# A change to a kernel

A Trainium2 kernel in Tile for eight cores. Each change is traced through the code before it is run; then its result is given, and at the end why.

## The inputs

From the reference program:

~~~python
kernel_name = 'mk_metaformer_d1_conv_nhwc256_r2_f0bee3'
~~~

The reference program's inputs, by name, type and shape, before any split over the cores:

~~~text
x: bfloat16 [4, 56, 56, 128]
L0_conv_w_reduce: bfloat16 [128, 32]
L0_conv_gamma: bfloat16 [32]
L0_conv_beta: bfloat16 [32]
L0_conv_mean: bfloat16 [32]
L0_conv_var: bfloat16 [32]
L0_conv_w_span: bfloat16 [32, 784]
L0_conv_b_span: bfloat16 [784]
L0_ffn_gate_w: bfloat16 [128, 8]
L0_ffn_gate_b: bfloat16 [8]
L0_ffn_W1: bfloat16 [8, 128, 256]
L0_ffn_b1: bfloat16 [8, 256]
L0_ffn_W2: bfloat16 [8, 256, 128]
L0_ffn_b2: bfloat16 [8, 128]
~~~

## The kernel

This version passes the check below. Lines that stand in the diff are not repeated here, as marked.

~~~python
# ... lines 1 to 3 stand in the diff
from concourse import mybir
BF = mybir.dt.bfloat16
F32 = mybir.dt.float32
# ... lines 7 to 25 stand in the diff
    x = ins["x"]
# ... lines 27 to 301 stand in the diff
~~~

## The check

Each version is built for the chip and then run in the instruction-level simulator with its race detector on. The run must end, and the outputs must be finite and agree with the reference within bounds. A version can fail by a data race, a semaphore race, a deadlock, NaN or inf, wrong values, a read of memory that it has not written, or a refusal by the build. The simulator fills memory that was never written with NaN and refuses most reads of bytes that still belong to an earlier tile. Tile gives a tile its slot at its first write; tiles of one tag take their slots in the order in which the code first writes them, while other ready work may be reordered; a deadlock over slots is found when the kernel is built.

## Change 1, to the kernel above

~~~diff
--- before.py
+++ after.py
@@ -1,3 +1,4 @@
+import ml_dtypes
 import numpy as np
 import concourse.bass as bass
 import concourse.tile as tile
@@ -7,19 +8,24 @@
 ALU = mybir.AluOpType
 ACT = mybir.ActivationFunctionType
 AX = mybir.AxisListType
+SW = 224
 def input_shard_spec():
     return {"x": (("core_a", "core_b"), None, None, None)}
 def _consts():
     eye = np.eye(128, dtype=np.float32)
-    sst = np.zeros((128, 208), np.float32)
-    mask = np.zeros((128, 64), np.float32)
-    for g in range(8):
-        for n in range(16):
-            sst[g * 16 + n, 96 + n] = 1.0
-            mask[g * 16 + n, g * 8:(g + 1) * 8] = 1.0
+    sst = np.zeros((128, 4, SW), np.float32)
+    mask = np.zeros((128, 16), np.float32)
+    one = np.ones((128, 1), np.float32)
+    one[0:32] = 0
+    one[64:96] = 0
+    for qd in range(4):
+        for j in range(2):
+            for n in range(16):
+                p = qd * 32 + j * 16 + n
+                sst[p, qd, 96 + n] = 1.0
+                mask[p, j * 8:(j + 1) * 8] = 1.0
     w8 = np.tile(np.arange(8, 0, -1, dtype=np.float32)[None, :], (128, 4))
-    ex = np.full((128, 32), np.e, np.float32)
-    return np.concatenate([eye, sst, mask, w8, ex], axis=1)
+    return np.concatenate([eye, sst.reshape(128, -1), mask, w8, one], axis=1).astype(ml_dtypes.bfloat16)
 def kernel(tc, ins, outs):
     nc = tc.nc
     out = outs[0]
@@ -27,275 +33,307 @@
     names = {k.replace("L0_conv_", "").replace("L0_ffn_", ""): v for k, v in ins.items()}
     pid = nc.partition_id()
     half = pid % 2
-    cst = nc.inline_tensor(_consts())
-    NB = 98
+    cst_np = _consts()
+    cst = nc.inline_tensor(cst_np)
+    zer = nc.inline_tensor(np.zeros((1, 14336), ml_dtypes.bfloat16))
+    CH = [(0, 4), (4, 4), (8, 4), (12, 2)]
+    HALVES = [(0, 8), (8, 6)]
     with tc.sbuf_pool(name="const", bufs=1) as cp, tc.sbuf_pool(name="big", bufs=1) as bp, \
             tc.tile_pool(name="dram", bufs=1, space=bass.MemoryType.DRAM) as dp, \
-            tc.sbuf_pool(name="wk", bufs=2) as wk:
-        D = dp.tile([16, 9, 16, 128], BF, name="D")
-        xt = bp.tile([112, 16, 128], BF, name="xt")
+            tc.sbuf_pool(name="wk", bufs=2) as wk, \
+            tc.psum_pool(name="psg", bufs=2) as psg, tc.psum_pool(name="psh", bufs=2) as psh, \
+            tc.psum_pool(name="psm", bufs=2) as psm:
+        D = dp.tile([16, 9 * 2048], BF, name="D")
+        F = dp.tile([8, 28, 56, 128], BF, name="F")
+        xt = bp.tile([112, 14, 128], BF, name="xt")
+        hx = bp.tile([112, 2, 128], BF, name="hx")
         row0 = nc.snap(half * 28)
         hrow = nc.snap(28 - half * 4)
+        hb = nc.snap((8 - half * 8) * 2048 + 128)
         xi = x[0]
         for dx in range(4):
             (nc.sync, nc.scalar)[dx % 2].dma_start(
-                out=xt[dx:112:4, 0:14, :],
+                out=xt[dx:112:4, :, :],
                 in_=xi[bass.ds(row0, 28), :, :].rearrange("r (bx dx) c -> r dx bx c", dx=4)[:, dx, :, :])
-        for q in range(4):
-            nc.gpsimd.dma_start(out=xt[q * 28:q * 28 + 28, 14:16, :],
-                                in_=xi[bass.ds(hrow + q, 1), :, :].rearrange("o (b p) c -> (o p) b c", b=2))
-        mh = cp.tile([128, 16], F32, name="mh")
-        nc.gpsimd.memset(mh[:], -0.5)
-        def rsqrt(dst, var, eps, e):
-            nc.gpsimd.tensor_scalar(dst, var, eps, None, ALU.add)
-            nc.gpsimd.tensor_tensor(dst, dst, e, ALU.pow)
-        cf = cp.tile([128, 128 + 208 + 64 + 64], F32, name="cf")
+        nc.gpsimd.dma_start(out=hx[:].rearrange("p a c -> p (a c)"),
+                            in_=xi[bass.ds(hrow, 4), :, :].rearrange("r (w j) c -> (r w) (j c)", j=2))
+        cf = cp.tile([128, cst_np.shape[1]], BF, name="cf")
         nc.sync.dma_start(out=cf[:], in_=cst[:, :])
-        ident = cp.tile([128, 128], BF, name="ident")
-        sst = cp.tile([128, 208], BF, name="sst")
-        nc.gpsimd.tensor_copy(ident[:], cf[:, 0:128])
-        nc.gpsimd.tensor_copy(sst[:], cf[:, 128:336])
-        mask = cf[:, 336:400]
-        w8 = cf[:112, 400:432].rearrange("p (b e) -> p b e", e=8)
-        ecst = cf[:112, 432:464].rearrange("p (b e) -> p b e", e=8)
+        ident = cf[:, 0:128]
+        sst = cf[:, 128:128 + 4 * SW].rearrange("p (q s) -> p q s", q=4)
+        o_ = 128 + 4 * SW
+        mask = cf[:, o_:o_ + 16]
+        w8 = cf[:112, o_ + 16:o_ + 48].rearrange("p (b e) -> p b e", e=8)
+        onec = cf[:, o_ + 48:o_ + 49]
+        XI = bp.tile([128, 7, 16, 128], BF, name="XI")
+        XIf = XI[:].rearrange("p a b c -> p (a b c)")
+        nc.gpsimd.dma_start(out=D[:].rearrange("n (r f) -> n r f", r=9)[:, 0:9:8, :],
+                            in_=zer[0:1, 0:2048].unsqueeze(1).broadcast_to([16, 2, 2048]))
+        for w in (10, 11, 12):
+            nz = len(range(w, 128, 13))
+            nc.gpsimd.dma_start(out=XIf[w:128:13, :], in_=zer[0:1, :].broadcast_to([nz, 14336]))
+        wrs = cp.tile([128, 32], BF, name="wrs")
+        nc.scalar.dma_start(out=wrs[:], in_=names["w_reduce"][:, :])
         wr = cp.tile([128, 97], BF, name="wr")
         nc.gpsimd.memset(wr[:], 0.0)
-        bn = cp.tile([97, 4], BF, name="bn")
-        nc.gpsimd.memset(bn[:, 0:1], 0.0)
-        nc.gpsimd.memset(bn[:, 1:2], 1.0)
-        nc.gpsimd.memset(bn[:, 2:3], 0.0)
-        nc.gpsimd.memset(bn[:, 3:4], 1.0)
+        bnr = cp.tile([4, 97], BF, name="bnr")
+        nc.gpsimd.memset(bnr[:], 0.0)
         wsp = cp.tile([97, 784], BF, name="wsp")
+        nc.gpsimd.memset(wsp[:], 0.0)
+        eps = cp.tile([128, 2], F32, name="eps")
+        nc.gpsimd.memset(eps[:, 0:1], 1e-6)
+        nc.gpsimd.memset(eps[:, 1:2], 1e-3)
+        mh = cp.tile([128, 4], F32, name="mh")
+        nc.gpsimd.memset(mh[:], -0.5)
+        for i, k in enumerate(("gamma", "beta", "mean", "var")):
+            (nc.sync, nc.scalar)[i % 2].dma_start(out=bnr[i:i + 1, 0:32], in_=names[k][:].rearrange("(o p) -> o p", o=1))
+        for t in (0, 64):
+            nc.sync.dma_start(out=wsp[t:t + 32, :], in_=names["w_span"][:, :])
+            nc.scalar.dma_start(out=wsp[t + 32:t + 33, :], in_=names["b_span"][:].rearrange("(o f) -> o f", o=1))
         wpad = cp.tile([97, 16, 176], BF, name="wpad")
-        nc.gpsimd.memset(wpad[:], 0.0)
-        for t in (0, 64):
-            nc.sync.dma_start(out=wr[:, t:t + 32], in_=names["w_reduce"][:, :])
-            for i, k in enumerate(("gamma", "beta", "mean", "var")):
-                nc.scalar.dma_start(out=bn[t:t + 32, i:i + 1], in_=names[k][:].rearrange("(p o) -> p o", o=1))
-            nc.sync.dma_start(out=wsp[t:t + 32, :], in_=names["w_span"][:, :])
-            nc.sync.dma_start(out=wsp[t + 32:t + 33, :], in_=names["b_span"][:].rearrange("(o f) -> o f", o=1))
-        for t in (0, 64):
-            nc.vector.tensor_copy(
-                wpad[t:t + 33, :, 0:169].rearrange("p g (a b) -> p g a b", b=13)[:, :, 3:10, 3:10],
-                wsp[t:t + 33, :].rearrange("p (g i j) -> p g i j", i=7, j=7))
-        bns = cp.tile([97, 2], F32, name="bns")
-        tmp97 = cp.tile([97, 1], F32, name="tmp97")
-        rsqrt(tmp97[:], bn[:, 3:4], 1e-3, mh[0:97, 0:1])
-        nc.vector.tensor_tensor(bns[:, 0:1], tmp97[:], bn[:, 0:1], ALU.mult)
-        tmp98 = cp.tile([97, 1], F32, name="tmp98")
-        nc.vector.tensor_tensor(tmp98[:], bn[:, 2:3], bns[:, 0:1], ALU.mult)
-        nc.vector.tensor_tensor(bns[:, 1:2], bn[:, 1:2], tmp98[:], ALU.subtract)
-        w1 = cp.tile([128, 8, 256], BF, name="w1")
-        nc.sync.dma_start(out=w1[:], in_=names["W1"][:, :, :].rearrange("e c h -> c e h"))
-        w2 = cp.tile([128, 8, 2, 128], BF, name="w2")
-        nc.sync.dma_start(out=w2[:], in_=names["W2"][:, :, :].rearrange("e (a h) c -> h e a c", a=2))
-        gw = cp.tile([128, 8], BF, name="gw")
-        nc.sync.dma_start(out=gw[:], in_=names["gate_w"][:, :])
-        gb = cp.tile([112, 8], BF, name="gb")
-        nc.sync.dma_start(out=gb[:], in_=names["gate_b"][:].rearrange("(o e) -> o e", o=1).broadcast_to([112, 8]))
-        b1r = cp.tile([16, 128], BF, name="b1r")
-        nc.sync.dma_start(out=b1r[:], in_=names["b1"][:, :].rearrange("e (a h) -> (e a) h", a=2))
-        b2 = cp.tile([8, 128], BF, name="b2")
-        nc.sync.dma_start(out=b2[:], in_=names["b2"][:, :])
+        nc.gpsimd.memset(wpad[:].rearrange("p a b -> p (a b)").bitcast(F32), 0.0)
+        dum = cp.tile([1, 2], F32, name="dum")
+        nc.scalar.activation(dum[:, 0:1], eps[0:1, 0:1], ACT.Sqrt)
         st = bp.tile([112, 16, 6], F32, name="st")
         mv = bp.tile([112, 16, 2], F32, name="mv")
         rs = bp.tile([112, 16], F32, name="rs")
+        nb1 = bp.tile([112, 16], F32, name="nb1")
         xn = bp.tile([112, 16, 128], BF, name="xn")
+        hn = bp.tile([112, 2, 128], BF, name="hn")
+        nc.gpsimd.memset(xn[:, 0, :], 0.0)
+        nc.gpsimd.memset(xn[:, 15, :], 0.0)
         for i in range(16):
-            nc.vector.bn_stats(st[:, i, :], xt[:, i, :])
+            nc.vector.bn_stats(st[:, i, :], xt[:, i, :] if i < 14 else hx[:, i - 14, :])
             nc.vector.bn_aggr(mv[:, i, :], st[:, i, :])
-        rsqrt(rs[:], mv[:, :, 1], 1e-6, mh[0:112, :])
+        nc.scalar.activation(rs[:], mv[:, :, 1], ACT.Sqrt, bias=eps[0:112, 0:1])
+        nc.vector.reciprocal(rs[:], rs[:])
+        nc.vector.scalar_tensor_tensor(nb1[:], mv[:, :, 0], -1.0, rs[:], ALU.mult, ALU.mult)
         for i in range(16):
-            nc.vector.tensor_scalar(xn[:, i, :], xt[:, i, :], mv[:, i, 0:1], rs[:, i:i + 1], ALU.subtract, ALU.mult)
-        zt = bp.tile([128, 256], BF, name="zt")
-        nc.gpsimd.memset(zt[:], 0.0)
-        zb = nc.snap(half * 8)
-        hb = nc.snap(8 - half * 8)
-        nc.scalar.dma_start(out=D[:, :, 0, :].rearrange("p b c -> (p b) c"), in_=zt[:].rearrange("p (a c) -> p a c", a=2)[:, 0, :][0:128, :]) if False else None
-        for col in (0, 15):
-            nc.scalar.dma_start(out=D[:, 0:8, col, :], in_=zt[0:128, 0:128])
-            nc.scalar.dma_start(out=D[:, 8, col, :], in_=zt[0:16, 0:128])
-        nc.gpsimd.dma_start(out=D[:, bass.ds(zb, 1), 1:15, :].rearrange("p o b c -> p (o b) c"),
-                            in_=zt[0:112, 0:256])
-        for by in range(7):
-            (nc.sync, nc.scalar)[by % 2].dma_start(out=D[:, by + 1, 1:15, :], in_=xn[by * 16:(by + 1) * 16, 0:14, :])
-        for q in range(4):
-            for b in range(2):
-                nc.gpsimd.dma_start(
-                    out=D[4 * q:4 * q + 4, bass.ds(hb, 1), 1 + 7 * b:8 + 7 * b, :].rearrange("d o b c -> (o b) d c"),
-                    in_=xn[q * 28:q * 28 + 28, 14 + b, :])
-        XI = bp.tile([128, 7, 14, 128], BF, name="XI")
-        nc.gpsimd.memset(XI[:].rearrange("p a b c -> p (a b c)").bitcast(F32), 0.0)
+            src = xt[:, i, :] if i < 14 else hx[:, i - 14, :]
+            dst = xn[:, i + 1, :] if i < 14 else hn[:, i - 14, :]
+            if i % 8 in (2, 5):
+                nc.scalar.activation(dst, src, ACT.Identity, bias=nb1[:, i:i + 1], scale=rs[:, i:i + 1])
+            elif i >= 14 or i == 8:
+                nc.gpsimd.tensor_scalar(dst, src, mv[:, i, 0:1], rs[:, i:i + 1], ALU.subtract, ALU.mult)
+            else:
+                nc.vector.tensor_scalar(dst, src, mv[:, i, 0:1], rs[:, i:i + 1], ALU.subtract, ALU.mult)
+        nc.sync.dma_start(out=D[:].rearrange("n (r f) -> r n f", r=9)[1:8, :, :],
+                          in_=xn[:].rearrange("p b c -> p (b c)"))
+        for l in range(2):
+            for j in range(2):
+                (nc.sync, nc.scalar)[j].dma_start(
+                    out=D[:, bass.ds(hb, 14 * 128)].rearrange("(q d) (b c) -> q d b c", d=4, c=128)[:, 2 * l + j, :, :],
+                    in_=hn[l:112:2, j, :])
         k = 0
         for h in range(10):
             q, sh = (h + 1) % 4, (h + 1) // 4
-            for (w0, w1_) in ((0, 3), (3, 7), (7, 10)):
-                dx, sw = (w0 + 1) % 4, (w0 + 1) // 4
-                n = w1_ - w0
-                eng = (nc.sync, nc.scalar)[k % 2]
+            for sw, (w0, w1_) in enumerate(((0, 3), (3, 7), (7, 10))):
+                px, off = q * 4 + (w0 + 1) % 4, (sh * 16 + sw) * 128
+                (nc.sync, nc.gpsimd, nc.sync)[k % 3].dma_start(
+                    out=XIf[h * 13 + w0:h * 13 + w1_, 0:14080], in_=D[px:px + w1_ - w0, off:off + 14080])
                 k += 1
-                eng.dma_start(out=XI[h * 13 + w0:h * 13 + w1_, :, :, :],
-                              in_=D[q * 4 + dx:q * 4 + dx + n, sh:sh + 7, sw:sw + 14, :])
-        rall = bp.tile([97, 16, 7, 14], BF, name="rall")
-        with tc.psum_pool(name="ps0", bufs=1) as ps0:
-            pt = ps0.tile([128, 14, 128], BF, name="pt")
-            for i in range(14):
-                nc.tensor.transpose(pt[:, i, 0:112], xn[:, i, :], ident[0:112, 0:112])
-            xnT = bp.tile([128, 14, 112], BF, name="xnT")
-            nc.vector.tensor_copy(xnT[:], pt[:, :, 0:112])
-            pr = ps0.tile([97, 4, 512], F32, name="pr")
-            for b in range(4):
-                nb = 4 if b < 3 else 2
-                nc.tensor.matmul(pr[:, b, 0:nb * 112], lhsT=wr[:], rhs=xnT[:, 4 * b:4 * b + nb, :])
-                nc.scalar.activation(
-                    rall[:, :, :, 4 * b:4 * b + nb].rearrange("p n y x -> p x y n"),
-                    pr[:, b, 0:nb * 112].rearrange("p (x y n) -> p x y n", x=nb, y=7),
-                    ACT.Relu, bias=bns[:, 1:2], scale=bns[:, 0:1])
-            pb = ps0.tile([128, 16], BF, name="pb")
-            nc.tensor.transpose(pb[:], b1r[:], ident[0:16, 0:16])
-            b1c = cp.tile([128, 16], F32, name="b1c")
-            nc.vector.tensor_copy(b1c[:], pb[:])
-        B = bp.tile([128, NB, 2, 128], BF, name="B")
-        P = bp.tile([128, 2, 7, 14, 64], BF, name="P")
-        with tc.psum_pool(name="psb", bufs=2) as psb, tc.psum_pool(name="psm", bufs=2) as psm:
-            ev = 0
-            for o in range(2):
-                for mi in range(16):
-                    pg = psb.tile([128, 2, 512], F32, name="pg")
-                    for s in range(4):
-                        for t in range(2):
-                            m = mi * 8 + 4 * t + s
-                            g, px = o * 8 + m // 16, m % 16
-                            q, dx = px // 4, px % 4
-                            off = (3 - q) * 13 + 3 - dx
-                            nc.tensor.matmul(
-                                pg[:, t, 0:392].rearrange("p (b s) -> p b s", s=4)[:, :, s],
-                                lhsT=wpad[64 * t:64 * t + 33, g, off:off + 128],
-                                rhs=rall[64 * t:64 * t + 33, px, :, :].rearrange("p y x -> p (y x)"))
+        nc.gpsimd.tensor_copy(wr[:, 0:32], wrs[:])
+        nc.gpsimd.tensor_copy(wr[:, 64:96], wrs[:])
+        nc.gpsimd.tensor_copy(bnr[:, 64:96], bnr[:, 0:32])
+        pbn = psm.tile([97, 4], BF, name="pbn", tag="ms")
+        nc.tensor.transpose(pbn[:], bnr[:], ident[0:4, 0:4])
+        bns = cp.tile([97, 2], F32, name="bns")
+        tb = cp.tile([97, 2], F32, name="tb")
+        nc.scalar.activation(tb[:, 0:1], pbn[:, 3:4], ACT.Sqrt, bias=eps[0:97, 1:2])
+        nc.vector.reciprocal(tb[:, 0:1], tb[:, 0:1])
+        nc.vector.tensor_tensor(bns[:, 0:1], tb[:, 0:1], pbn[:, 0:1], ALU.mult)
+        nc.vector.tensor_tensor(tb[:, 1:2], bns[:, 0:1], pbn[:, 2:3], ALU.mult)
+        nc.vector.scalar_tensor_tensor(bns[:, 1:2], tb[:, 1:2], -1.0, pbn[:, 1:2], ALU.mult, ALU.add)
+        nc.vector.tensor_tensor(bns[:, 1:2], bns[:, 1:2], onec[0:97, :], ALU.add)
+        nc.vector.tensor_copy(
+            wpad[:, :, 0:169].rearrange("p g (a b) -> p g a b", b=13)[:, :, 3:10, 3:10],
+            wsp[:].rearrange("p (g i j) -> p g i j", i=7, j=7))
+        nc.scalar.activation(dum[:, 1:2], dum[:, 0:1], ACT.Gelu)
+        w1 = cp.tile([128, 8, 256], BF, name="w1")
+        nc.gpsimd.dma_start(out=w1[:], in_=names["W1"][:, :, :].rearrange("e c h -> c e h"))
+        w2 = cp.tile([128, 8, 2, 128], BF, name="w2")
+        nc.gpsimd.dma_start(out=w2[:], in_=names["W2"][:, :, :].rearrange("e (a h) c -> h e a c", a=2))
+        gw = cp.tile([128, 8], BF, name="gw")
+        nc.gpsimd.dma_start(out=gw[:], in_=names["gate_w"][:, :])
+        gb = cp.tile([112, 8], BF, name="gb")
+        nc.gpsimd.dma_start(out=gb[:], in_=names["gate_b"][:].rearrange("(o e) -> o e", o=1).broadcast_to([112, 8]))
+        b1r = cp.tile([16, 128], BF, name="b1r")
+        nc.gpsimd.dma_start(out=b1r[:], in_=names["b1"][:, :].rearrange("e (a h) -> (e a) h", a=2))
+        b2 = cp.tile([8, 128], BF, name="b2")
+        nc.gpsimd.dma_start(out=b2[:], in_=names["b2"][:, :])
+        rall = []
+        for hf, (b0, nbx) in enumerate(HALVES):
+            pt = psm.tile([128, 8, 128], BF, name="pt", tag="ms")
+            for i in range(nbx):
+                nc.tensor.transpose(pt[:, i, 0:112], xn[:, 1 + b0 + i, :], ident[0:112, 0:112])
+            xnT = bp.tile([128, 8, 112], BF, name=f"xnT{hf}")
+            nc.vector.tensor_copy(xnT[:, 0:nbx, :], pt[:, 0:nbx, 0:112])
+            pr = psg.tile([97, 2, 512], F32, name="pr", tag="pg")
+            hw = nbx // 2
+            for b in range(2):
+                nc.tensor.matmul(pr[:, b, 0:hw * 112], lhsT=wr[:], rhs=xnT[:, hw * b:hw * b + hw, :])
+            ra = bp.tile([97, 16, nbx * 7], BF, name=f"ra{hf}")
+            nc.scalar.activation(
+                ra[:].rearrange("p n (t k) -> p t k n", t=2),
+                pr[:, :, 0:hw * 112].rearrange("p t (k n) -> p t k n", n=16),
+                ACT.Relu, bias=bns[:, 1:2], scale=bns[:, 0:1])
+            rall.append(ra)
+        pb = psm.tile([128, 16], BF, name="pb", tag="ms")
+        nc.tensor.transpose(pb[:], b1r[:], ident[0:16, 0:16])
+        b1c = cp.tile([128, 16], F32, name="b1c")
+        nc.vector.tensor_copy(b1c[:], pb[:])
+        fin = bp.tile([112, 14, 128], BF, name="fin")
+        def bgen(hf):
+            nbx = HALVES[hf][1]
+            nblk = nbx * 7
+            B = bp.tile([128, nblk, 256], BF, name=f"B{hf}")
+            for g in range(16):
+                pg = psg.tile([128, 2, 512], F32, name="pg", tag="pg")
+                for s in range(8):
                     for t in range(2):
-                        dst = B[:, :, o, mi * 8 + 4 * t:mi * 8 + 4 * t + 4]
-                        src = pg[:, t, 0:392].rearrange("p (b s) -> p b s", s=4)
-                        if ev % 4 != 3:
-                            nc.scalar.activation(dst, src, ACT.Copy)
-                        else:
-                            nc.vector.tensor_copy(dst, src)
-                        ev += 1
-                for bx in range(14):
-                    pm = psm.tile([128, 7, 64], F32, name="pm")
-                    for by in range(7):
-                        blk = by * 14 + bx
-                        nc.tensor.matmul(pm[:, by, :], lhsT=B[:, blk, o, :], rhs=XI[:, by, bx, o * 64:(o + 1) * 64])
-                    nc.vector.tensor_tensor(P[:, o, :, bx, :], pm[:], mask.unsqueeze(1).broadcast_to([128, 7, 64]), ALU.mult)
-        fin = bp.tile([112, 14, 128], BF, name="fin")
-        with tc.psum_pool(name="pst", bufs=1) as pst, tc.psum_pool(name="psx", bufs=2) as psx, \
-                tc.psum_pool(name="psh", bufs=2) as psh, tc.psum_pool(name="psy", bufs=2) as psy, \
-                tc.psum_pool(name="psf", bufs=1) as psf:
-            for cb in range(4):
-                nb = 4 if cb < 3 else 2
-                bs = slice(4 * cb, 4 * cb + nb)
-                tp = pst.tile([112, 4, 128], F32, name="tp")
-                for o in range(2):
-                    oc = slice(o * 64, (o + 1) * 64)
-                    nc.tensor.matmul(tp[:, 0:nb, oc], lhsT=ident[0:112, 0:112], rhs=xt[:, bs, oc], start=True, stop=False)
-                    for by in range(7):
-                        nc.tensor.matmul(tp[:, 0:nb, oc], lhsT=sst[:, 96 - 16 * by:208 - 16 * by],
-                                         rhs=P[:, o, by, bs, :], start=False, stop=(by == 6))
-                ts = wk.tile([112, 4, 128], F32, name="ts")
-                nc.scalar.activation(ts[:, 0:nb, :], tp[:, 0:nb, :], ACT.Copy)
-                st2 = wk.tile([112, 4, 6], F32, name="st2")
-                mv2 = wk.tile([112, 4, 2], F32, name="mv2")
-                rs2 = wk.tile([112, 4], F32, name="rs2")
-                for i in range(nb):
-                    nc.vector.bn_stats(st2[:, i, :], ts[:, i, :])
-                    nc.vector.bn_aggr(mv2[:, i, :], st2[:, i, :])
-                rsqrt(rs2[:, 0:nb], mv2[:, 0:nb, 1], 1e-5, mh[0:112, 0:nb])
-                xn2 = wk.tile([112, 4, 128], BF, name="xn2")
-                for i in range(nb):
-                    nc.vector.tensor_scalar(xn2[:, i, :], ts[:, i, :], mv2[:, i, 0:1], rs2[:, i:i + 1], ALU.subtract, ALU.mult)
-                px_ = psx.tile([128, 4, 112], BF, name="px_", tag="px")
-                for i in range(nb):
-                    nc.tensor.transpose(px_[:, i, :], xn2[:, i, :], ident[0:112, 0:112])
-                xT = wk.tile([128, 4, 112], BF, name="xT")
-                nc.vector.tensor_copy(xT[:, 0:nb, :], px_[:, 0:nb, :])
-                pl = psx.tile([112, 4, 8], F32, name="pl", tag="px")
-                for i in range(nb):
-                    nc.tensor.matmul(pl[:, i, :], lhsT=xT[:, i, :], rhs=gw[:])
-                lg = wk.tile([112, 4, 8], F32, name="lg")
-                nc.vector.tensor_tensor(lg[:, 0:nb, :], pl[:, 0:nb, :], gb[:].unsqueeze(1).broadcast_to([112, nb, 8]), ALU.add)
-                m1 = wk.tile([112, 4], F32, name="m1")
-                nc.vector.tensor_reduce(m1[:, 0:nb], lg[:, 0:nb, :], AX.X, ALU.max)
-                d = wk.tile([112, 4, 8], F32, name="d")
-                bc = lambda t_: t_[:, 0:nb].unsqueeze(2).broadcast_to([112, nb, 8])
-                nc.vector.tensor_tensor(d[:, 0:nb, :], lg[:, 0:nb, :], bc(m1), ALU.subtract)
-                E_ = wk.tile([112, 4, 8], F32, name="E_")
-                nc.gpsimd.tensor_tensor(E_[:, 0:nb, :], ecst[:, 0:nb, :], d[:, 0:nb, :], ALU.pow)
-                sm = wk.tile([112, 4], F32, name="sm")
-                nc.vector.tensor_reduce(sm[:, 0:nb], E_[:, 0:nb, :], AX.X, ALU.add)
-                rc = wk.tile([112, 4], F32, name="rc")
-                nc.vector.reciprocal(rc[:, 0:nb], sm[:, 0:nb])
-                def first_max(src, thr, nm):
-                    eq = wk.tile([112, 4, 8], F32, name="eq" + nm)
-                    nc.vector.tensor_tensor(eq[:, 0:nb, :], src[:, 0:nb, :], thr, ALU.is_ge)
-                    sc = wk.tile([112, 4, 8], F32, name="sc" + nm)
-                    nc.vector.tensor_tensor(sc[:, 0:nb, :], eq[:, 0:nb, :], w8[:, 0:nb, :], ALU.mult)
-                    mx = wk.tile([112, 4], F32, name="mx" + nm)
-                    nc.vector.tensor_reduce(mx[:, 0:nb], sc[:, 0:nb, :], AX.X, ALU.max)
-                    oh = wk.tile([112, 4, 8], F32, name="oh" + nm)
-                    nc.vector.tensor_tensor(oh[:, 0:nb, :], sc[:, 0:nb, :], bc(mx), ALU.is_equal)
-                    return oh
-                oh1 = first_max(lg, bc(m1), "a")
-                d2 = wk.tile([112, 4, 8], F32, name="d2")
-                nc.vector.scalar_tensor_tensor(d2[:, 0:nb, :], oh1[:, 0:nb, :], -1e30, d[:, 0:nb, :], ALU.mult, ALU.add)
-                m2 = wk.tile([112, 4], F32, name="m2")
-                nc.vector.tensor_reduce(m2[:, 0:nb], d2[:, 0:nb, :], AX.X, ALU.max)
-                oh2 = first_max(d2, bc(m2), "b")
-                cw = wk.tile([112, 4, 8], F32, name="cw")
-                nc.vector.tensor_tensor(cw[:, 0:nb, :], oh1[:, 0:nb, :], oh2[:, 0:nb, :], ALU.add)
-                nc.vector.tensor_tensor(cw[:, 0:nb, :], cw[:, 0:nb, :], E_[:, 0:nb, :], ALU.mult)
-                nc.vector.tensor_tensor(cw[:, 0:nb, :], cw[:, 0:nb, :], bc(rc), ALU.mult)
-                cwb = wk.tile([112, 4, 8], BF, name="cwb")
-                nc.vector.tensor_copy(cwb[:, 0:nb, :], cw[:, 0:nb, :])
-                pc = psx.tile([8, 4, 112], BF, name="pc", tag="px")
-                for i in range(nb):
-                    nc.tensor.transpose(pc[:, i, :], cwb[:, i, :], ident[0:112, 0:112])
-                cwT = wk.tile([8, 4, 112], BF, name="cwT")
-                nc.vector.tensor_copy(cwT[:, 0:nb, :], pc[:, 0:nb, :])
-                P2 = wk.tile([112, 8, 4, 128], BF, name="P2")
-                for eq in range(2):
-                    hs = wk.tile([128, 4, 2, 448], BF, name="hs")
-                    for e4 in range(4):
-                        e = eq * 4 + e4
-                        for a in range(2):
-                            ph = psh.tile([128, 448], F32, name="ph")
-                            nc.tensor.matmul(ph[:, 0:nb * 112], lhsT=w1[:, e, a * 128:(a + 1) * 128],
-                                             rhs=xT[:, 0:nb, :])
-                            nc.scalar.activation(hs[:, e4, a, 0:nb * 112], ph[:, 0:nb * 112], ACT.Gelu,
-                                                 bias=b1c[:, 2 * e + a:2 * e + a + 1])
+                        px = 8 * t + s
+                        off = (3 - px // 4) * 13 + 3 - px % 4
+                        nc.tensor.matmul(
+                            pg[:, t, 0:nblk * 8].rearrange("p (b s) -> p b s", s=8)[:, :, s],
+                            lhsT=wpad[64 * t:64 * t + 33, g, off:off + 128],
+                            rhs=rall[hf][64 * t:64 * t + 33, px, :])
+                dst = B[:, :, g * 16:g * 16 + 16].rearrange("p n (t s) -> p t n s", t=2)
+                src = pg[:, :, 0:nblk * 8].rearrange("p t (n s) -> p t n s", s=8)
+                if (g * (9, 6)[hf]) % 16 < (9, 6)[hf]:
+                    nc.scalar.activation(dst, src, ACT.Copy)
+                else:
+                    nc.vector.tensor_copy(dst, src)
+            return B
+        def main(B, hf, ci):
+            c0, nb = CH[ci]
+            P = bp.tile([128, 2, 7, 2, 32], BF, name=f"P{ci}")
+            pm = psg.tile([128, 2, 512], F32, name="pm", tag="pg")
+            nbk = nb // 2
+            for b in range(nbk):
+                for by in range(7):
+                    for x2 in range(2):
+                        bx = c0 + 2 * b + x2
+                        blk = (bx - HALVES[hf][0]) * 7 + by
+                        for st_ in range(2):
+                            for qd in range(4):
+                                gp = st_ * 4 + qd
+                                f0 = (by * 2 + x2) * 32 + st_ * 16
+                                nc.tensor.matmul(pm[32 * qd:32 * qd + 32, b, f0:f0 + 16],
+                                                 lhsT=B[:, blk, gp * 32:gp * 32 + 32],
+                                                 rhs=XI[:, by, bx, gp * 16:gp * 16 + 16])
+            nc.vector.tensor_tensor(
+                P[:, 0:nbk].rearrange("p b y x (s c) -> p b (y x s) c", c=16),
+                pm[:, 0:nbk, 0:448].rearrange("p b (k c) -> p b k c", c=16),
+                mask.unsqueeze(1).unsqueeze(1).broadcast_to([128, nbk, 28, 16]), ALU.mult)
+            tp = psm.tile([128, 4, 128], F32, name="tp", tag="ms")
+            nc.tensor.matmul(tp[:, 0:nb, :], lhsT=ident[0:64, :], rhs=xt[0:64, c0:c0 + nb, :], start=True, stop=False)
+            tv = tp[:, 0:nb, :].rearrange("p b (s q c) -> p q b s c", s=2, q=4)
+            for by in range(7):
+                for qd in range(4):
+                    nc.tensor.matmul(tv[:, qd], lhsT=sst[:, qd, 96 - 16 * by:SW - 16 * by],
+                                     rhs=P[:, 0:nbk, by, :, :],
+                                     start=False, stop=False, skip_group_check=True)
+            nc.tensor.matmul(tp[:, 0:nb, :], lhsT=ident[64:112, :], rhs=xt[64:112, c0:c0 + nb, :], start=False, stop=True)
+            return tp
+        def chunk(ci, tp):
+            c0, nb = CH[ci]
+            bs = slice(c0, c0 + nb)
+            ts = wk.tile([112, 4, 128], F32, name="ts")
+            nc.scalar.activation(ts[:, 0:nb, :], tp[0:112, 0:nb, :], ACT.Copy)
+            st2 = wk.tile([112, 4, 6], F32, name="st2")
+            mv2 = wk.tile([112, 4, 2], F32, name="mv2")
+            rs2 = wk.tile([112, 4], F32, name="rs2")
+            for i in range(nb):
+                nc.vector.bn_stats(st2[:, i, :], ts[:, i, :])
+                nc.vector.bn_aggr(mv2[:, i, :], st2[:, i, :])
+            nc.gpsimd.tensor_scalar(rs2[:, 0:nb], mv2[:, 0:nb, 1], 1e-5, None, ALU.add)
+            nc.gpsimd.tensor_tensor(rs2[:, 0:nb], rs2[:, 0:nb], mh[0:112, 0:nb], ALU.pow)
+            xn2 = wk.tile([112, 4, 128], BF, name="xn2")
+            for i in range(nb):
+                (nc.vector, nc.gpsimd)[i % 2].tensor_scalar(xn2[:, i, :], ts[:, i, :], mv2[:, i, 0:1], rs2[:, i:i + 1], ALU.subtract, ALU.mult)
+            px_ = psm.tile([128, 4, 112], BF, name="px_", tag="ms")
+            for i in range(nb):
+                nc.tensor.transpose(px_[:, i, :], xn2[:, i, :], ident[0:112, 0:112])
+            xT = wk.tile([128, 4, 112], BF, name="xT")
+            nc.vector.tensor_copy(xT[:, 0:nb, :], px_[:, 0:nb, :])
+            pl = psm.tile([112, 4, 8], F32, name="pl", tag="ms")
+            for i in range(nb):
+                nc.tensor.matmul(pl[:, i, :], lhsT=xT[:, i, :], rhs=gw[:])
+            sm_ = lambda nm, dt=F32: wk.tile([112, 4, 8], dt, name=nm)
+            s4_ = lambda nm: wk.tile([112, 4], F32, name=nm)
+            N = lambda t_: t_[:, 0:nb]
+            bc = lambda t_: t_[:, 0:nb].unsqueeze(2).broadcast_to([112, nb, 8])
+            V, G = nc.vector, nc.gpsimd
+            lg, m1, d = sm_("lg"), s4_("m1"), sm_("d")
+            V.tensor_tensor(N(lg), N(pl), gb[:].unsqueeze(1).broadcast_to([112, nb, 8]), ALU.add)
+            V.tensor_reduce(N(m1), N(lg), AX.X, ALU.max)
+            V.tensor_tensor(N(d), N(lg), bc(m1), ALU.subtract)
+            t_, nu, de, E_ = sm_("t_"), sm_("nu"), sm_("de"), sm_("E_")
+            nc.scalar.activation(N(t_), N(d), ACT.Tanh, scale=0.5)
+            G.tensor_scalar(N(nu), N(t_), 1.0, None, ALU.add)
+            G.tensor_scalar(N(de), N(t_), -1.0, 1.0, ALU.mult, ALU.add)
+            V.reciprocal(N(de), N(de))
+            V.tensor_tensor(N(E_), N(nu), N(de), ALU.mult)
+            smm, rc = s4_("smm"), s4_("rc")
+            V.tensor_reduce(N(smm), N(E_), AX.X, ALU.add)
+            V.reciprocal(N(rc), N(smm))
+            def first_max(dd, nm):
+                sc, mx, oh = sm_("sc" + nm), s4_("mx" + nm), sm_("oh" + nm)
+                V.scalar_tensor_tensor(N(sc), N(dd), 0.0, N(w8), ALU.is_ge, ALU.mult)
+                V.tensor_reduce(N(mx), N(sc), AX.X, ALU.max)
+                V.tensor_tensor(N(oh), N(sc), bc(mx), ALU.is_equal)
+                return oh
+            oh1 = first_max(d, "a")
+            d2, m2 = sm_("d2"), s4_("m2")
+            V.scalar_tensor_tensor(N(d2), N(oh1), -1e30, N(d), ALU.mult, ALU.add)
+            V.tensor_reduce(N(m2), N(d2), AX.X, ALU.max)
+            V.tensor_tensor(N(d2), N(d2), bc(m2), ALU.subtract)
+            oh2 = first_max(d2, "b")
+            cw, cwb = sm_("cw"), sm_("cwb", BF)
+            V.tensor_tensor(N(cw), N(oh1), N(oh2), ALU.add)
+            V.tensor_tensor(N(cw), N(cw), N(E_), ALU.mult)
+            V.tensor_tensor(N(cw), N(cw), bc(rc), ALU.mult)
+            G.tensor_copy(N(cwb), N(cw))
+            pc = psm.tile([8, 4, 112], BF, name="pc", tag="ms")
+            for i in range(nb):
+                nc.tensor.transpose(pc[:, i, :], cwb[:, i, :], ident[0:112, 0:112])
+            cwT = wk.tile([8, 4, 112], BF, name="cwT")
+            V.tensor_copy(cwT[:, 0:nb, :], pc[:, 0:nb, :])
+            hs = wk.tile([128, 8, 2, 464], BF, name="hs")
+            for e in range(8):
+                for a in range(2):
+                    ph = psh.tile([128, 448], F32, name="ph")
+                    nc.tensor.matmul(ph[:, 0:nb * 112], lhsT=w1[:, e, a * 128:(a + 1) * 128], rhs=xT[:, 0:nb, :])
+                    nc.scalar.activation(hs[:, e, a, 0:nb * 112], ph[:, 0:nb * 112], ACT.Gelu,
+                                         bias=b1c[:, 2 * e + a:2 * e + a + 1])
+            P2 = wk.tile([112, 8, 4, 128], BF, name="P2")
+            for i in range(nb):
+                py = psg.tile([112, 8, 128], F32, name="py", tag="pg")
+                for e in range(8):
+                    for a in range(2):
+                        nc.tensor.matmul(py[:, e, :], lhsT=hs[:, e, a, i * 112:i * 112 + 112],
+                                         rhs=w2[:, e, a, :], start=(a == 0), stop=(a == 1))
+                V.tensor_tensor(P2[:, :, i, :], py[:], cw[:, i, :].unsqueeze(2).broadcast_to([112, 8, 128]), ALU.mult)
+            pf = psm.tile([112, 4, 128], F32, name="pf", tag="ms")
+            for e in range(8):
+                nc.tensor.matmul(pf[:, 0:nb, :], lhsT=ident[0:112, 0:112], rhs=P2[:, e, 0:nb, :],
+                                 start=(e == 0), stop=(e == 7))
+                if e == 0:
                     for i in range(nb):
-                        py = psy.tile([112, 4, 128], F32, name="py")
-                        for e4 in range(4):
-                            for a in range(2):
-                                nc.tensor.matmul(py[:, e4, :], lhsT=hs[:, e4, a, i * 112:(i + 1) * 112],
-                                                 rhs=w2[:, eq * 4 + e4, a, :], start=(a == 0), stop=(a == 1))
-                        nc.vector.tensor_tensor(P2[:, eq * 4:eq * 4 + 4, i, :], py[:],
-                                                cw[:, i, eq * 4:eq * 4 + 4].unsqueeze(2).broadcast_to([112, 4, 128]), ALU.mult)
-                pf = psf.tile([112, 4, 128], F32, name="pf")
-                for e in range(8):
-                    nc.tensor.matmul(pf[:, 0:nb, :], lhsT=ident[0:112, 0:112], rhs=P2[:, e, 0:nb, :],
-                                     start=(e == 0), stop=(e == 7))
-                    if e == 0:
-                        for i in range(nb):
-                            nc.tensor.matmul(pf[:, i, :], lhsT=cwT[:, i, :], rhs=b2[:], start=False, stop=False,
-                                             skip_group_check=True)
-                nc.vector.tensor_tensor(fin[:, bs, :], pf[:, 0:nb, :], ts[:, 0:nb, :], ALU.add)
-        every = bp.tile([112, 8, 1792], BF, name="every")
-        with tc.collective(replica_groups=[list(range(8))], shared_outs=[every[:]], sems=1) as cc:
-            (recv,) = cc.sems
-            cc.remote_dma_broadcast_einops(every[:], fin[:].rearrange("p b c -> p (b c)"), remote_sem=recv, repeat="R p f -> S p R f")
-            cc.wait_inc(recv, 16, acquire=[every[:]])
-        for r in range(8):
-            for dx in range(4):
-                eng = (nc.sync, nc.scalar)[(r * 4 + dx) % 2]
-                eng.dma_start(
-                    out=out[r // 2, 28 * (r % 2):28 * (r % 2) + 28, :, :].rearrange("r (b d) c -> r d b c", d=4)[:, dx, :, :],
-                    in_=every[dx:112:4, r, :].rearrange("p (b c) -> p b c", c=128))
+                        nc.tensor.matmul(pf[:, i, :], lhsT=cwT[:, i, :], rhs=b2[:], start=False, stop=False,
+                                         skip_group_check=True)
+            V.tensor_tensor(fin[:, bs, :], pf[:, 0:nb, :], ts[:, 0:nb, :], ALU.add)
+        for hf in range(2):
+            B = bgen(hf)
+            for ci in (2 * hf, 2 * hf + 1):
+                tp = main(B, hf, ci)
+                chunk(ci, tp)
+        Fv = F[:].rearrange("r h (b d) c -> r h d b c", d=4)
+        with tc.collective(replica_groups=[list(range(8))], shared_outs=[F[:]], sems=4) as cc:
+            for ci, (c0, nb) in enumerate(CH):
+                for dx in range(4):
+                    cc.remote_dma_broadcast_einops(Fv[:, :, dx, c0:c0 + nb, :], fin[dx:112:4, c0:c0 + nb, :],
+                                                   remote_sem=cc.sems[ci], repeat="R p b c -> S R p b c", exact_deps=True)
+                cc.wait_inc(cc.sems[ci], 64, acquire=[F[:, :, 4 * c0:4 * (c0 + nb), :]])
+                nc.sync.dma_start(out=out.rearrange("n (h r) w c -> (n h r) w c", h=2)[:, 4 * c0:4 * (c0 + nb), :],
+                                  in_=F[:].rearrange("r h w c -> (r h) w c")[:, 4 * c0:4 * (c0 + nb), :])
~~~

### Trace

1. The hunks, in order.
 - Constants: `SW = 224`, `sst` becomes (128, 4, 224), `mask` (128, 16), a column `one`, all bf16 in `cf`.
 - Pools: PSUM pools opened once, `psg`, `psh`, `psm`, two buffers each; DRAM tiles `D` [16, 18432] and `F` [8, 28, 56, 128].
 - Loading: halo in `hx`, `XI` widened to 16 columns and zeroed by DMA, batch-norm rows in `bnr`, `hn`, `xn` with zero border blocks.
 - Reduction into `ra0`/`ra1`, generation `bgen` in halves, `main` with 32-partition output tiles, `chunk` with tanh softmax.
 - Output: broadcasts into `F` on four semaphores, one wait and one store per chunk.

2. PSUM space. `psg` tiles (`pr`, `pg`, `pm`, `py`) take at most 4096 B, 2 banks x 2 = 4. `psh` has `ph` at 1792 B, 1 bank x 2 = 2. `psm` tag `ms` has at most 2048 B (`pt`, `tp`), 1 x 2 = 2. Total 8 banks of 8. SBUF: about 19 KiB const, 104 KiB big and 60 KiB for two buffers of `wk`, far below 208 KiB.

3. Can slots deadlock? Order on `ms`: `pbn`, `pt`, `pt`, `pb`, then `tp`, `px_`, `pl`, `pc`, `pf` per chunk. `pl` takes `tp`'s slot after `ts` is copied; `pc` takes `px_`'s slot after `xT`; `pf` takes `pl`'s after `lg`. Each release needs only earlier tiles. On `pg`: `pr` x2, 16 `pg`, `pm`, `py` x4, `pm`; each is evacuated by a reader that needs no later tile. `ra`, `B` and `P` carry separate names (`ra0`, `ra1`), so the single-buffer pool should hold them apart. No cycle.

4. Halo. `hx` partition is q*28+w, with pixel 2w+j. With w = 2b+l the pixel is 4b+(2l+j), so dx = 2l+j. `hn[l:112:2, j, :]` runs 56 partitions as (q, b), and the destination `[:, 2 * l + j, :, :]` is [4, 14, 128] in the same order. The element counts agree; the former kernel paired [7, 4, 128] with [28, 128], so unequal ranks are accepted. `hb` is 8*2048+128 for half 0 and 128 for half 1; the last end is 16512+1792 = 18304, under 18432. The zero DMA on rows 0 and 8 is traced earlier on the same tile, so the write-after-write is ordered.

5. Main `D` write: rows 1 to 7, source partition by*16+px, 16 blocks. Are blocks 0 and 15 of `xn` written? `nc.gpsimd.memset(xn[:, 0, :], 0.0)` and the one for 15 do it. Blocks 1 to 14 come from i = 0..13. Every part of D is covered: rows 0 and 8 by zeros, rows 1..7 by `xn`.

6. `XI`. Copy of 14080 elements from `off`: for h = 9, sh = 2, sw = 2, off = 34*128 = 4352, end 18432, exactly the row's length. Element (by, bx) sits at (by*16+bx)*128, the last used one ending at 110*128 = 14080. Partitions with p mod 13 in 10..12 are zeroed: w = 10 gives 10 partitions including 127, w = 11 and 12 give 9. The unwritten last 256 elements are blocks (6, 14) and (6, 15); `main` reads bx up to 13. No unwritten read.

7. Batch norm. `bnr` is memset, then columns 0:32 loaded, then copied to 64:96. The transpose gives [97, 4]. Row 32 has var 0: sqrt(0.001) is finite, scale 0, bias 0 plus `onec`. `onec` is 1 at 32..63 and 96..127, so rows 32 and 96 of `ra` become 1, the bias row. Rows 0..31 get beta minus mean times scale. Vector instructions take one PSUM input each, and bf16 reads at 2-byte offsets are legal, as the Trainium skill states on its PSUM page.

8. Block order. pr columns are (x, y, n); `ra` index is t*hw*7 + x*7 + y = bx_local*7+by. `main` uses `(bx - HALVES[hf][0]) * 7 + by`. They agree in both halves (56 and 42 blocks).

9. `bgen`. px = 8t+s; t selects partition 64*t and bank t of `pg`. The two row tiles write different banks. Widths 448 and 336 fit a bank. Evacuation puts group g at B columns g*16 + 8t+s. `wsp` is memset first, so the copy of all 97 rows into `wpad` reads written bytes. The largest slice is 42+128 = 170 of 176.

10. gp = 4*st_+qd covers B columns gp*32..+32, two groups of 16 pixels, against 16 channels gp*16..+16; mask keeps j's own 8. f0 + 16 tops out at 13*32+16+16 = 448. Output at partition 32*qd, legal column tiles 0, 32, 64, 96. Each is a single start matmul, so clearing bits in its quadrant loses no partial sum. Column tiles may share a bank.

11. Does `tp` accumulate properly? The first matmul covers 128 partitions and nb*128 columns with start. `tv[:, qd]` gives channel s*64+qd*16+c = gp*16+c; `P[:, 0:nbk, by]` streams (b, x, s, c), the same order, 128 elements at nb = 4 and 64 at nb = 2. `sst` slices: by = 0 is 96:224, by = 6 is 0:128; one lands at m = 16*by+n.

12. Row tiles in `tp`: the first matmul uses rows 0..63, the last `ident[64:112, :]` rows 64..111, same bank. The Trainium skill (PSUM page) warns of two row tiles at once in one bank. Between them stand 28 matmuls over all 128 rows, and matmuls start and complete in program order. They do not run at once; closed.

13. Softmax. d <= 0, exp(d) = (1+tanh(d/2))/(1-tanh(d/2)); the divisor lies in 1..2, so nothing overflows. `first_max` tests d >= 0, true at the maximum exactly; after `-1e30` and subtraction of `m2` the second maximum is again exactly 0. w8 values 1..8 are exact in bf16. The first-index tie rule stays.

14. FFN. `py` e 0..3 in bank 0, 4..7 in bank 1; a = 0 and 1 are adjacent, so a later start only clears bits of finished groups. `pf` keeps the former bias insertion. `hs` columns read are below nb*112.

15. Collective. `Fv[:, :, dx, c0:c0+nb, :]` is [8, 28, nb, 128], R p b c. Four broadcasts raise one semaphore, each worth 16 by the former `wait_inc(recv, 16)`, so 64 is met only when all four have landed; chunks use separate semaphores. All cores issue and wait in one order, so no cycle. The store reads columns 4*c0 on, disjoint from later arrivals. Row r*28+h equals n*56+half*28+h in `out`. How `exact_deps` and a DRAM shared output are treated lies in the library and is not printed.

16. Weighing. No certain fault was found. The riskiest new access is the offset copy into `XI` with its unwritten tail, closed by bx <= 13 and the end at 14080; next is the multi-semaphore broadcast into `F`, closed by the full count of 64. The forecast is a pass, with residual risk in the collective and in build rules for the column tiles.

Verdict before the run: it passes the check (chance of passing: 75 in 100).

### Result

The version failed with a data race.

~~~text
concourse.bass_interp.WorkerRaceCondition: Worker process crashed during simulation: 1 (exit code 1), 2 (exit code 1), 3 (exit code 1), 4 (exit code 1), 5 (exit code 1), 6 (exit code 1), 7 (exit code 1), 8 (exit code 1)
Worker 1 raised bass_rust.PsumBankConflict: PSUM bank conflict (core 0): PE WRITE(tp_1449) and the earlier PE WRITE(tp_1449) both use PSUM bank 7, partitions 0-31, and nothing orders them: the earlier instruction is PE instruction #1718 and engine PE is only synchronized with PE instructions through #1716. PSUM collision: two Tensor Engine matmuls from different row tiles (stationary operands at SBUF partitions 0 and 64, tiling mode 64x128) write the same PSUM bank quadrant (partitions 0-127 and 0-127) without ordering. The PE array runs different row tiles of one tiling mode concurrently; on  [cut]
Prior Instruction I-1450 :  PE Matmult out=[dt.float32@tp_1449_set:[[512, 128], [1, 512]]] in=[dt.bfloat16@xt_125_set+512:[[1792, 64], [1, 512]], dt.bfloat16@cf_270_set:[[1073, 64], [1, 128]]] start_tensor_calc=True stop_tensor_calc=False tile_size=(64, 128) tile_position=(0, 0) ldweights=False  layer=timed_kernel
Current Instruction I-1479 :  PE Matmult out=[dt.float32@tp_1449_set:[[512, 128], [1, 512]]] in=[dt.bfloat16@xt_125_set+115200:[[1792, 48], [1, 512]], dt.bfloat16@cf_270_set+68672:[[1073, 48], [1, 128]]] start_tensor_calc=False stop_tensor_calc=True tile_size=(64, 128) tile_position=(64, 0) ldweights=False  update:S[PE_88]+=30 layer=timed_kernel
Prior Instruction Traceback:
File "kernel.py", line 329, in kernel
tp = main(B, hf, ci)
File "kernel.py", line 229, in main
nc.tensor.matmul(tp[:, 0:nb, :], lhsT=ident[0:64, :], rhs=xt[0:64, c0:c0 + nb, :], start=True, stop=False)
~~~

## Trying a fix

Step 12 names this pair and wrongly closes it: I-1450 has rows 0-63, tile_position (0, 0); I-1479 has rows 64-111, tile_position (64, 0). Both write tp's bank 7, and the 28 products between them are no synchronization. One 112-row product removes the pair.

~~~diff
--- before.py
+++ after.py
@@ -227,5 +227,5 @@
                 mask.unsqueeze(1).unsqueeze(1).broadcast_to([128, nbk, 28, 16]), ALU.mult)
             tp = psm.tile([128, 4, 128], F32, name="tp", tag="ms")
-            nc.tensor.matmul(tp[:, 0:nb, :], lhsT=ident[0:64, :], rhs=xt[0:64, c0:c0 + nb, :], start=True, stop=False)
+            nc.tensor.matmul(tp[:, 0:nb, :], lhsT=ident[0:112, :], rhs=xt[:, c0:c0 + nb, :], start=True, stop=True)
             tv = tp[:, 0:nb, :].rearrange("p b (s q c) -> p q b s c", s=2, q=4)
             for by in range(7):
@@ -233,6 +233,5 @@
                     nc.tensor.matmul(tv[:, qd], lhsT=sst[:, qd, 96 - 16 * by:SW - 16 * by],
                                      rhs=P[:, 0:nbk, by, :, :],
-                                     start=False, stop=False, skip_group_check=True)
-            nc.tensor.matmul(tp[:, 0:nb, :], lhsT=ident[64:112, :], rhs=xt[64:112, c0:c0 + nb, :], start=False, stop=True)
+                                     start=False, stop=(by == 6), skip_group_check=True)
             return tp
         def chunk(ci, tp):
~~~

A 112-row operand needs the full row tile, as the sst products do, so no two 64-row tiles meet in tp. Its start clears the bits and writes all 128 partitions, the last 16 with zeros; the 28 products then accumulate. The stop flags change no data. The new risk is how the group check treats the quarter-width stops. Faults that this crash hid, above all in the collective, weigh more. Chance of passing: 73 in 100.

The patched version passed the check.

The run confirms that one full-height residual product clears the conflict and that quarter-width stops are accepted; which `stop` flags were needed was not tested alone, and the patched version was not run on a chip. The patch cures the fault: no second row tile is left in the group, and no wait is added. It gives up only the split of the residual and one matmul per chunk. The printed code shows no other place to mend.

## Why change 1 failed

The rule is the message's: two row tiles of one tiling mode may not write one PSUM bank quadrant unless something orders them. The Trainium skill's PSUM page quotes the vendor to the same effect and leaves that order to software. Before the change `lhsT=ident[0:112, 0:112]` made the residual of each 64-channel half one product in a single row tile, so its `tp` had no such pair.

For a chip the case is unclear (not run). A real overlap raises an error or corrupts sums, but the TensorE page says matmuls start and complete in program order, and the runs here do not show whether the 28 full-row matmuls between keep the two tiles apart.

The trace in hindsight. Step 12 found the pair and closed it wrongly: "They do not run at once; closed." It took issue and completion order over the `sst` matmuls as the ordering the checker wants. `main` prints nothing that makes the last `xt` matmul wait for the first, and step 12 never compared the slices with the former kernel's 112-row products.

Step 9 was sound: `bgen` also uses two row tiles, but sends them to banks t = 0 and 1.

Step 16 inherited the error of step 12: it ranked the copy into `XI` and the broadcast into `F` as the riskiest new accesses and left the two row tiles in `tp` out of the residual risk.

Step 15 argued from cores that "issue and wait in one order". `cc.wait_inc` executes nothing by default; it makes later accesses to the acquired part of `F` wait for the count. The count holds: here each `repeat=` push gives 16 per broadcast, 64 for four, and the patched version keeps those lines and passes.

To carry over. When two matmuls of one tiling mode take their operands from different row tiles (start partitions 0 and 64 here) and write one PSUM bank quadrant, as the parts of a split contraction do, look for a wait between them, or make them one product or give each its own bank; queue order and full-row matmuls in between did not satisfy the checker here.
